# A change to a kernel

A Trainium2 kernel in raw Bass for eight cores. Each change is traced through the code before it is run; then its result is given, and at the end why.

## The inputs

From the reference program:

~~~python
kernel_name = 'mk_seq_postln_d1_jaxref_1024_c28d5e'
def setup_inputs(seed: int = 0):
    np.random.seed(seed)
    _w = jnp.asarray
    def _L0_attn_setup():
        import jax, jax.numpy as jnp
        import numpy as np
        DIM = 1024
        B, S = (4, 4096)
        key = jax.random.key(seed)
        ks = jax.random.split(key, 8)
        scale = 1.0 / np.sqrt(DIM)
        x = jax.random.normal(ks[0], (B, S, DIM), dtype=jnp.float32)
        Wk = jax.random.normal(ks[1], (DIM, DIM), dtype=jnp.float32) * scale
        Wv = jax.random.normal(ks[2], (DIM, DIM), dtype=jnp.float32) * scale
        Wr = jax.random.normal(ks[3], (DIM, DIM), dtype=jnp.float32) * scale
        Wo = jax.random.normal(ks[4], (DIM, DIM), dtype=jnp.float32) * scale
        time_decay = jax.random.normal(ks[5], (DIM,), dtype=jnp.float32) * 0.01 - 5.0
        time_first = jax.random.normal(ks[6], (DIM,), dtype=jnp.float32) * 0.01
        return {'x': x, 'Wk': Wk, 'Wv': Wv, 'Wr': Wr, 'Wo': Wo, 'time_decay': time_decay, 'time_first': time_first}
    _L0_attn_in = _L0_attn_setup()
    def _L0_ffn_setup():
        import jax, jax.numpy as jnp
        import numpy as np
        IN_F = 1024
        OUT_F = 1024
        N_EXPERTS = 8
        TOP_K = 2
        key = jax.random.key(seed)
        ks = jax.random.split(key, 5)
        scale_in = 1.0 / np.sqrt(IN_F)
        x = jax.random.normal(ks[0], (4, 2048, IN_F), dtype=jnp.float32)
        W_experts = jax.random.uniform(ks[1], (N_EXPERTS, OUT_F, IN_F), jnp.float32, -scale_in, scale_in)
        b_experts = jax.random.uniform(ks[2], (N_EXPERTS, OUT_F), jnp.float32, -scale_in, scale_in)
        W_router = jax.random.uniform(ks[3], (N_EXPERTS, IN_F), jnp.float32, -scale_in, scale_in)
        b_router = jax.random.uniform(ks[4], (N_EXPERTS,), jnp.float32, -scale_in, scale_in)
        return {'x': x, 'W_experts': W_experts, 'b_experts': b_experts, 'W_router': W_router, 'b_router': b_router}
    _L0_ffn_in = _L0_ffn_setup()
    _d = {
        "L0_attn_x": _L0_attn_in["x"],
        "L0_attn_Wk": _L0_attn_in["Wk"],
        "L0_attn_Wv": _L0_attn_in["Wv"],
        "L0_attn_Wr": _L0_attn_in["Wr"],
        "L0_attn_Wo": _L0_attn_in["Wo"],
        "L0_attn_time_decay": _L0_attn_in["time_decay"],
        "L0_attn_time_first": _L0_attn_in["time_first"],
        "L0_ffn_W_experts": _L0_ffn_in["W_experts"],
        "L0_ffn_b_experts": _L0_ffn_in["b_experts"],
        "L0_ffn_W_router": _L0_ffn_in["W_router"],
        "L0_ffn_b_router": _L0_ffn_in["b_router"],
    }
    _x0 = _d["L0_attn_x"]
    _d["L0_attn_x"] = jax.random.normal(jax.random.fold_in(jax.random.key(seed), 1), (8, 2048, 1024), dtype=_x0.dtype)
    del _x0
    return _d
~~~

## The kernel

This version passes the check below. Parts that the changes do not touch are left out, as marked.

~~~python
import numpy as np
import concourse.bass as bass
import concourse.mybir as mybir
from concourse.bass_utils import run_bass_kernel_spmd
from contextlib import ExitStack
F32 = mybir.dt.float32
BF16 = mybir.dt.bfloat16
I32 = mybir.dt.int32
AF = mybir.ActivationFunctionType
ALU = mybir.AluOpType
AX = mybir.AxisListType
T = 2048
D = 1024
DC = 8
NE = 8
NCH = 4
TT = 16
GT = (8, 5, 3)
G0 = (0, 8, 13)
EARLY = 9
NT = 39
REACH = (23, 33, NT)
TD = 11
TL = 3
EPS = 1e-5
W0 = 16512
SEQ = [(c, ec) for c in (0, 1) for ec in range(DC)] + [(2, ec) for ec in range(5)]
# ... lines 28 to 30 left out
POS = {unit: u for u, unit in enumerate(SEQ)}
def build_nc():
    nc = bass.Bass("TRN2", target_bir_lowering=False)
    xh = nc.dram_tensor("xh", [NCH, 4, 128, 1024], F32, kind="ExternalInput").ap()
    xt = nc.dram_tensor("xt", [T, D], F32, kind="ExternalInput").ap()
    wp = nc.dram_tensor("wp", [DC, 3, 128, 1024], F32, kind="ExternalInput").ap()
    wo = nc.dram_tensor("wo", [D, D], F32, kind="ExternalInput").ap()
    we = nc.dram_tensor("we", [NE, D, D], F32, kind="ExternalInput").ap()
    wrt = nc.dram_tensor("wrt", [128, DC * NE], F32, kind="ExternalInput").ap()
    brt = nc.dram_tensor("brt", [128, NE], F32, kind="ExternalInput").ap()
    bex = nc.dram_tensor("bex", [NE, D], F32, kind="ExternalInput").ap()
    td = nc.dram_tensor("td", [128, DC], F32, kind="ExternalInput").ap()
    tf = nc.dram_tensor("tf", [128, DC], F32, kind="ExternalInput").ap()
    out = nc.dram_tensor("out", [T, D], F32, kind="ExternalOutput").ap()
    xs_d = nc.dram_tensor("xs_d", [NT * 128, D], BF16).ap()
    ys_d = nc.dram_tensor("ys_d", [NT * 128, D], BF16).ap()
    with ExitStack() as outer:
        def osb(name, shape, dt=F32, st=outer):
            return st.enter_context(nc.sbuf_tensor(name, shape, dt))
        def sem(name):
            return outer.enter_context(nc.semaphore(name))
# ... lines 52 to 54 left out
        W = [osb(f"W{dc}", [128, NE * 1024], BF16) for dc in range(DC)]
# ... lines 56 to 127 left out
        psR = outer.enter_context(nc.psum_tensor("psR", [128, 512], F32))
        psY = outer.enter_context(nc.psum_tensor("psY", [128, 1024], F32))
        with ExitStack() as q1:
            psT = q1.enter_context(nc.psum_tensor("psT", [128, 1024], BF16))
        psB = outer.enter_context(nc.psum_tensor("psB", [128, 512], F32))
        with ExitStack() as q2:
            psP = [q2.enter_context(nc.psum_tensor(f"psP{i}", [128, 512], F32)) for i in range(4)]
        pr = [outer.enter_context(nc.psum_tensor(f"pr{i}", [128, 1024], F32)) for i in range(2)]
# ... lines 136 to 143 left out
        d_zero = sem("d_zero")
        d_sc = [sem(f"d_sc{g}") for g in range(3)]
        d_xs = [sem(f"d_xs{i}") for i in range(5)]
        d_ys = [sem(f"d_ys{i}") for i in range(3)]
# ... lines 148 to 155 left out
        pe_v, pe_k, pe_r = sem("pe_v"), sem("pe_k"), sem("pe_r")
        v_ev, kv_done, th_ev, attn_done = sem("v_ev"), sem("kv_done"), sem("th_ev"), sem("attn_done")
        dve_step, act_step = sem("dve_step"), sem("act_step")
        pe_y, y_done, ln_done, x1_done = sem("pe_y"), sem("y_done"), sem("ln_done"), sem("x1_done")
# ... lines 160 to 167 left out
        def xcol(c, dc):
            o = 7 * 1024 + dc % 2 * 512
            return W[c % 2 * 4 + dc // 2][:, o:o + 512]
        def group(i):
            return (i >= G0[1]) + (i >= G0[2])
        def obuf(i):
            return psY if i < 11 else pr[i % 2]
        def fbuf(j):
            return pr[j % 2] if j < 8 else ring[(j - 8) % 3]
        def wcol(ec, kind, dc):
            n = ec * 3 + kind
            o = (4 + n // 8) * 1024 + dc * 128
            return W[n % 8][:, o:o + 128]
        def dcol_of(i, k):
            o = ((i - TD) * 2 + k) * 128
            return X1[:, o:o + 128]
        block = outer.enter_context(nc.Block())
        @block.gpsimd
        def _(g):
            def xpiece(c, i, s):
                g.dma_start(out=W[c % 2 * 4 + i][:, 7 * 1024:8 * 1024], in_=xh[c, i, :, :]).then_inc(s, 16)
            def wblock(ec, kind):
                n = ec * 3 + kind
                o = (4 + n // 8) * 1024
                g.dma_start(out=W[n % 8][:, o:o + 1024], in_=wp[ec, kind, :, :]).then_inc(d_w[n], 16)
            def expert(e, dcs=range(DC)):
                for dc in dcs:
                    g.dma_start(out=W[dc][:, e * 1024:(e + 1) * 1024],
                                in_=we[e, dc * 128:(dc + 1) * 128, :]).then_inc(d_we[e], 16)
            xpiece(0, 0, d_x0[0])
            wblock(0, 0)
            for i in range(1, 4):
                xpiece(0, i, d_x0[i])
            wblock(0, 1)
            wblock(0, 2)
            g.iota(iota_c[:], [[1, 128]], base=0, channel_multiplier=-1)
            g.iota(eidx[:], [[1, NE]], base=-64, channel_multiplier=0, allow_small_or_imprecise_dtypes=True)
            g.iota(kthr[:, 0:16], [[1, 16]], base=1, channel_multiplier=0, allow_small_or_imprecise_dtypes=True)
            g.iota(kthr[:, 16:32], [[1, 16]], base=0, channel_multiplier=0, allow_small_or_imprecise_dtypes=True)
            g.iota(jidx[:], [[1, NT]], base=0, channel_multiplier=0,
                   allow_small_or_imprecise_dtypes=True).then_inc(iota_done, 1)
            for ec in range(1, DC):
                for kind in range(3):
                    wblock(ec, kind)
            for i in range(4):
                xpiece(1, i, d_x[1])
            g.dma_start(out=wob[:].rearrange("p (dc o) -> p dc o", dc=DC),
                        in_=wo.rearrange("(dc p) o -> p dc o", p=128)).then_inc(d_wo, 16)
            g.dma_start(out=wrt_sb[:], in_=wrt[:, :]).then_inc(d_wrt, 16)
            g.wait_ge(pe_r, 8)
            for i in range(4):
                xpiece(2, i, d_x[2])
            expert(0)
            expert(1)
            g.wait_ge(pe_r, 16)
            for i in range(4):
                xpiece(3, i, d_x[3])
            expert(2)
            expert(3, range(7))
            def scatter(tiles, s):
                for t in tiles:
                    for k in range(2):
                        g.indirect_dma_start(
                            out=xs_d,
                            out_offset=bass.IndirectOffsetOnAxis(ap=slot[:, k * TT + t:k * TT + t + 1], axis=0),
                            in_=X1[:, t * 1024:(t + 1) * 1024], in_offset=None).then_inc(s, 16)
            def over_block(n):
                g.wait_ge((pe_v, pe_k, pe_r)[n % 3], POS[3, n // 3] + 1)
                expert(4 + n // 8, (n % 8,))
            for n in range(9):
                over_block(n)
            g.wait_ge(pe_r, POS[2, 7] + 1)
            expert(7, range(4))
            g.wait_ge(d_zero, 16)
            expert(3, (7,))
            for n in range(9, 15):
                over_block(n)
            g.wait_ge(slot_done, 1)
            g.wait_ge(x1_done, GT[0])
            scatter(range(0, 2), d_sc[0])
            for n in range(15, 18):
                over_block(n)
            scatter(range(2, 4), d_sc[0])
            for n in range(18, 21):
                over_block(n)
            scatter(range(4, 6), d_sc[0])
            for n in range(21, 24):
                over_block(n)
            g.wait_ge(pe_r, 32)
            expert(7, range(4, 8))
            scatter(range(6, 8), d_sc[0])
            for grp in (1, 2):
                g.wait_ge(slot_done, grp + 1)
                g.wait_ge(x1_done, G0[grp] + GT[grp])
                scatter(range(G0[grp], G0[grp] + GT[grp]), d_sc[grp])
                if grp == 1:
                    g.wait_ge(pe_rt, TT)
                    g.dma_start(out=bexb[:], in_=bex[:, :]).then_inc(d_bex, 16)
            def gather(t, k, dst, s):
                g.indirect_dma_start(
                    out=dst[:], out_offset=None, in_=ys_d[0:REACH[group(t)] * 128, :],
                    in_offset=bass.IndirectOffsetOnAxis(ap=slot[:, k * TT + t:k * TT + t + 1], axis=0)
                ).then_inc(s, 16)
            def stored(grp):
                for i in range(3):
                    g.wait_ge(d_ys[i], 16 * len(range(i, REACH[grp], 3)))
            stored(0)
            for t in range(TT - TL):
                if t == G0[1]:
                    stored(1)
                if t == 2:
                    g.wait_ge(bia_done, TT)
                if t >= 3:
                    g.wait_ge(z_done, t - 2)
                gather(t, 0, g1b[t % 3], d_g1[t % 3])
                gather(t, 1, g2b[t % 3], d_g2[t % 3])
            stored(2)
            for t in range(TT - TL, TT):
                gather(t, 0, gt[t - TT + TL][0], d_gt[t - TT + TL])
                gather(t, 1, gt[t - TT + TL][1], d_gt[t - TT + TL])
        @block.tensor
        def _(t):
            te_reg = t.alloc_register("te_reg")
            def unit(u):
                c, ec = SEQ[u]
                for kind in range(3):
                    done = (pe_v, pe_k, pe_r)[kind]
                    n = 3 * u + kind
                    if c == 0:
                        t.wait_ge(d_w[ec * 3 + kind], 16)
                    if c and ec == 0 and kind == 0:
                        t.wait_ge(d_x[c], 64)
                    if n >= 4:
                        t.wait_ge((v_ev, kv_done, th_ev)[(n - 4) % 3], (n - 4) // 3 + 1)
                    for dc in range(DC):
                        if n == 0 and dc % 2 == 0:
                            t.wait_ge(d_x0[dc // 2], 16)
                        ins = t.matmul(psP[n % 4][:, :], wcol(ec, kind, dc), xcol(c, dc),
                                       start=(dc == 0), stop=(dc == DC - 1))
                    ins.then_inc(done, 1)
            def omm(i):
                c = i // 4
                ps = obuf(i)
                if i == 0:
                    t.wait_ge(d_wo, 16)
                if i == 11:
                    t.wait_ge(v_ev, 32)
                    t.wait_ge(kv_done, 32)
                    t.wait_ge(th_ev, 32)
                if 1 <= i <= 10:
                    t.wait_ge(y_done, i)
                if i >= 13:
                    t.wait_ge(y_done, i - 1)
                for dc in range(DC):
                    t.wait_ge(attn_done, POS[c, dc] + 1)
                    for h in range(2):
                        ins = t.matmul(ps[:, h * 512:(h + 1) * 512],
                                       X1[:, i * 1024 + dc * 128:i * 1024 + (dc + 1) * 128],
                                       wob[:, dc * 1024 + h * 512:dc * 1024 + (h + 1) * 512],
                                       start=(dc == 0), stop=(dc == DC - 1))
                ins.then_inc(pe_y, 1)
            def otr(i):
                t.wait_ge(x1_done, i + 1)
                if i == 0:
                    t.wait_ge(consts_done, 1)
                else:
                    t.wait_ge(x1T_ev, i)
                for dc in range(DC):
                    ins = t.transpose(psT[:, dc * 128:(dc + 1) * 128],
                                      X1[:, i * 1024 + dc * 128:i * 1024 + (dc + 1) * 128], ident[:])
                ins.then_inc(pe_tp, 1)
            def ort(i):
                t.wait_ge(x1T_ev, i + 1)
                if i == 0:
                    t.wait_ge(d_wrt, 16)
                if i == 8:
                    t.wait_ge(slot_done, 1)
                if i == G0[2]:
                    t.wait_ge(lg_done, 2)
                for dc in range(DC):
                    ins = t.matmul(psR[:, i * 8:(i + 1) * 8], x1T[:, dc * 128:(dc + 1) * 128],
                                   wrt_sb[:, dc * 8:(dc + 1) * 8], start=(dc == 0), stop=(dc == DC - 1))
                ins.then_inc(pe_rt, 1)
            def rank(grp):
                nt = GT[grp]
                n, o = nt * 8, 128
                t.wait_ge(sel_done, grp + 1)
                if grp:
                    t.wait_ge(slot_done, grp)
                ps = psY if grp else psR
                if grp == 1:
                    t.wait_ge(y_done, 11)
                t.matmul(ps[:, o:o + n], low_q[:], selb[:, 0:n], start=True, stop=False)
                t.matmul(ps[:, o:o + n], sum_q[:], incb[:, 0:n], start=False, stop=True)
                t.matmul(ps[:, 256:264], sum_q[:], bass.AP(incb, nt - 1, [[64, 128], [nt, 8]]),
                         start=True, stop=True).then_inc(pe_rank, 1)
            def fmm(j):
# ... lines 365 to 382 left out
                for dc in range(DC):
                    if j < 3 and dc == 4:
                        ort(13 + j)
                    if j < 2 and dc == 4:
                        otr(14 + j)
                    if j == 4 and dc == 4:
                        rank(2)
                    if 11 <= j < 15 and dc == 4:
                        bias(2 * j - 22)
# ... lines 392 to 399 left out
                    for dc in range(DC):
                        t.free_register(t.to_reg(v * 2 + (W0 + dc * 16384)))
                    t.free_register(t.to_reg(v * 2))
                t.free_register(t.to_reg(col + 512))
                t.free_register(t.to_reg(col))
            def gtr(b):
                t.wait_ge(gate_done, (1, 3)[b])
                if b == 0:
                    t.wait_ge(x1T_ev, TT)
                else:
                    t.wait_ge(bia_done, 8)
                for k in range(8):
                    i = b * 8 + k
                    grp = group(i)
                    nt = GT[grp]
                    src = bass.AP(gd[grp], i - G0[grp], [[gd[grp].shape[1], 128], [nt, 8]])
                    ins = t.transpose(psT[0:8, k * 128:(k + 1) * 128], src, ident[:])
                ins.then_inc(pe_gt, 1)
            def bias(i):
                t.wait_ge(gT_ev, i // 8 + 1)
                if i == 0:
                    t.wait_ge(d_bex, 16)
                    t.wait_ge(slot_done, 3)
                else:
                    t.wait_ge(bia_done, i)
                for h, ps in ((0, psB), (1, psR)):
                    ins = t.matmul(ps[:, :], gT[:, i % 8 * 128:(i % 8 + 1) * 128], bexb[:, h * 512:(h + 1) * 512],
                                   start=True, stop=True)
                ins.then_inc(pe_bia, 1)
            def total(i):
                n = i - TD
                t.wait_ge(bia_done, TT)
                if n < 3:
                    t.wait_ge(yb_ev, NT - 2 + n)
                else:
                    t.wait_ge(o_done, i - 2)
                for h in range(2):
                    hs = slice(h * 512, (h + 1) * 512)
                    t.matmul(fbuf(NT + n)[:, hs], ident[:], X1[:, i * 1024 + h * 512:i * 1024 + (h + 1) * 512],
                             start=True, stop=False)
            def add(i):
                n = i - TD
                t.wait_ge(dg_done, n + 1)
                if i < TT - TL:
                    t.wait_ge(d_g1[i % 3], 16 * (i // 3 + 1))
                    t.wait_ge(d_g2[i % 3], 16 * (i // 3 + 1))
                    got = (g1b[i % 3], g2b[i % 3])
                else:
                    t.wait_ge(d_gt[i - TT + TL], 32)
                    got = gt[i - TT + TL]
                for k in range(2):
                    for h in range(2):
                        hs = slice(h * 512, (h + 1) * 512)
                        ins = t.matmul(fbuf(NT + n)[:, hs], dcol_of(i, k), got[k][:, hs], start=False, stop=(k == 1))
                ins.then_inc(pe_sum, 1)
            for u in range(24):
                unit(u)
                if u in (10, 12, 14, 16):
                    i = u // 2 - 5
                    if i >= 2:
                        ort(i - 2)
                    if i:
                        otr(i - 1)
                    omm(i)
                if u == 17:
                    ort(2)
                    omm(4)
                    otr(3)
                if u in (19, 21, 23):
                    i = u // 2 - 4
                    ort(i - 2)
                    otr(i - 1)
                    omm(i)
            unit(24)
            ort(6)
            otr(7)
            unit(25)
            ort(7)
            unit(26)
            unit(27)
            omm(8)
            unit(28)
            rank(0)
            unit(29)
            otr(8)
            omm(9)
            unit(30)
            ort(8)
            unit(31)
            otr(9)
            omm(10)
            ort(9)
            omm(11)
            otr(10)
            omm(12)
            ort(10)
            otr(11)
            omm(13)
            ort(11)
            otr(12)
            omm(14)
            ort(12)
            otr(13)
            omm(15)
            t.wait_ge(y_done, 11)
            for k in range(16):
                t.matmul(psY[:, 0:512], ident[:], wob[:, 0:512], start=True, stop=True)
            for j in range(NT):
                fmm(j)
                if j == 0:
                    rank(1)
                if j == 5:
                    gtr(0)
                if 11 <= j < 15:
                    bias(2 * j - 21)
                if j == 15:
                    gtr(1)
                if 17 <= j < 21:
                    bias(2 * j - 25)
            for i in range(TD, TD + 3):
                total(i)
            add(TD)
            add(TD + 1)
            for k in range(28):
                t.matmul(psB[:, :], ident[:], X1[:, TD * 1024:TD * 1024 + 512], start=True, stop=True)
            add(TD + 2)
            for i in range(TD + 3, TT):
                total(i)
                add(i)
        @block.vector
        def _(v):
            nstep = 0
            def step(ins):
                nonlocal nstep
                nstep += 1
                ins.then_inc(dve_step, 1)
                v.wait_ge(dve_step, nstep)
            def ts(o, i, s1, op0, s2=None, op1=None):
                if op1 is None:
                    return v.tensor_scalar(out=o, in0=i, scalar1=s1, scalar2=None, op0=op0)
                return v.tensor_scalar(out=o, in0=i, scalar1=s1, scalar2=s2, op0=op0, op1=op1)
            def tt(o, a, b, op):
                return v.tensor_tensor(out=o, in0=a, in1=b, op=op)
            def unit(u):
                c, ec = SEQ[u]
                b = u % 2
                v.wait_ge(v_ev, u + 1)
                v.wait_ge(pe_k, u + 1)
                if u:
                    v.wait_ge(attn_done, u)
                tt(kv[:], psP[(3 * u + 1) % 4][:, :], vb[b][:], ALU.mult).then_inc(kv_done, 1)
                if c == 0:
                    v.memset(st[:, 0:1], 0.0)
                else:
                    v.tensor_copy(out=st[:, 0:1], in_=carry[:, ec:ec + 1])
                v.wait_ge(kv_done, u + 1)
                step(v.tensor_tensor_scan(out=st[:, 1:513], data0=bass.AP(dcol, ec, [[DC, 128], [0, 512]]),
                                          data1=kv[:], initial=0.0 if c == 0 else carry[:, ec:ec + 1],
                                          op0=ALU.mult, op1=ALU.add))
                if c < NCH - 1:
                    v.tensor_copy(out=carry[:, ec:ec + 1], in_=st[:, 512:513])
                step(v.scalar_tensor_tensor(out=kv[:], in0=kv[:], scalar=eucol[:, ec:ec + 1],
                                            in1=st[:, 0:512], op0=ALU.mult, op1=ALU.add))
                v.wait_ge(th_ev, u + 1)
                v.scalar_tensor_tensor(
                    out=bass.AP(X1, c * 4096 + ec * 128, [[TT * 1024, 128], [1024, 4], [1, 128]]),
                    in0=th[b][:].rearrange("p (i t) -> p i t", i=4), scalar=1.0,
                    in1=kv[:].rearrange("p (i t) -> p i t", i=4),
                    op0=ALU.add, op1=ALU.mult).then_inc(attn_done, 1)
            def moments(src, k, mv, neg, done):
                b = k % 2
                v.bn_stats(out=bns[:, b * 12:b * 12 + 6], in_=src[:, 0:512])
                step(v.bn_stats(out=bns[:, b * 12 + 6:b * 12 + 12], in_=src[:, 512:1024]))
                step(v.bn_aggr(out=mv[:, 2 * k:2 * k + 2], in_=bns[:, b * 12:b * 12 + 12]))
                ts(neg[:, k:k + 1], mv[:, 2 * k:2 * k + 1], -1.0, ALU.mult).then_inc(done, 1)
            def norm(i):
                ps = obuf(i)
                y = xr[i % 3]
                v.wait_ge(pe_y, i + 1)
                v.wait_ge(d_xr[i % 3], 16 * (i // 3 + 1))
                tt(y[:], ps[:, :], y[:], ALU.add).then_inc(y_done, 1)
                v.wait_ge(y_done, i + 1)
                moments(y, i, mv1, neg1, ln_done)
            def views(grp):
                nt = GT[grp]
                def et(buf, o=0):
                    return bass.AP(buf, o, [[buf.shape[1], 128], [nt, 8], [1, nt]])
                def te_(buf, o=0):
                    return bass.AP(buf, o, [[buf.shape[1], 128], [1, nt], [nt, 8]])
                def per_tile(buf):
                    return bass.AP(buf, G0[grp], [[buf.shape[1], 128], [0, 8], [1, nt]])
                def per_exp(buf, o=0):
                    return bass.AP(buf, o, [[buf.shape[1], 128], [1, 8], [0, nt]])
                return nt, et, te_, per_tile, per_exp
            def pairs(grp, src):
                nt = GT[grp]
                n = nt * 8
                both = bass.AP(rf, G0[grp], [[2 * TT, 128], [TT, 2], [1, nt]])
                step(tt(rcc[:, 0:2 * n].rearrange("p (k n) -> p k n", k=2),
                        oh[grp][:].rearrange("p (k n) -> p k n", k=2),
                        bass.AP(src, 0, [[src.shape[1], 128], [0, 2], [1, n]]), ALU.mult))
                step(v.reduce_sum(out=both, in_=bass.AP(rcc, 0, [[128, 128], [n, 2], [1, nt], [nt, 8]]), axis=AX.X))
                return both
            def top2(grp):
                nt, et, te_, per_tile, per_exp = views(grp)
                t0 = G0[grp]
                own = slice(t0, t0 + nt)
                n = nt * 8
                o = oh[grp]
                v.wait_ge(pe_rt, t0 + nt)
                tt(et(lg[grp]), bass.AP(psR, t0 * 8, [[512, 128], [1, 8], [8, nt]]), per_exp(brt_sb),
                   ALU.add).then_inc(lg_done, 1)
                v.wait_ge(lg_done, grp + 1)
                for k, src, m in ((0, lg[grp], mx1), (1, rcb, mx2)):
                    if k:
                        step(v.scalar_tensor_tensor(out=rcb[:, 0:n], in0=o[:, 0:n], scalar=-1e30,
                                                    in1=lg[grp][:, 0:n], op0=ALU.mult, op1=ALU.add))
                    step(v.reduce_max(out=m[:, own], in_=te_(src), axis=AX.X))
                    step(tt(et(rca), et(src), per_tile(m), ALU.is_equal))
                    step(tt(et(rca), et(rca), per_exp(eidx), ALU.mult))
                    step(v.tensor_reduce(out=rf[:, own], in_=te_(rca), axis=AX.X, op=ALU.min))
                    step(tt(et(o, k * n), et(rca), per_tile(rf), ALU.is_equal))
                step(tt(selb[:, 0:n], o[:, 0:n], o[:, n:2 * n], ALU.add))
                v.tensor_tensor_scan(out=incb[:, 0:n], data0=seg[grp][:, 0:n], data1=selb[:, 0:n],
                                     initial=0.0, op0=ALU.mult, op1=ALU.add).then_inc(sel_done, 1)
            def slots(grp):
                nt, et, te_, per_tile, per_exp = views(grp)
                n = nt * 8
                here = slice(grp * 8, grp * 8 + 8)
                new = slice(8 + grp * 8, 16 + grp * 8)
                v.wait_ge(pe_rank, grp + 1)
                ps = psY if grp else psR
                rk = bass.AP(ps, 128, [[ps.shape[1], 128], [nt, 8], [1, nt]])
                if grp == 0:
                    v.wait_ge(attn_done, 29)
                    cmp3 = cmpA[:, 0:256].rearrange("p (e k) -> p e k", e=8)
                    step(tt(cmp3, bass.AP(psR, 256, [[512, 128], [1, 8], [0, 32]]),
                            bass.AP(kthr, 0, [[32, 128], [0, 8], [1, 32]]), ALU.is_ge))
                    step(v.reduce_sum(out=nfull[:], in_=cmp3[:, :, 0:16], axis=AX.X))
                    step(v.reduce_sum(out=ceil[:, 0:8], in_=cmp3[:, :, 16:32], axis=AX.X))
                    v.tensor_copy(out=segs[:, 0:8], in_=nfull[:])
                    step(tt(segs[:, 8:16], ceil[:, 0:8], nfull[:], ALU.subtract))
                    step(v.tensor_tensor_scan(out=cend[:, 0:16], data0=one32[:, 0:16], data1=segs[:, 0:16],
                                              initial=0.0, op0=ALU.mult, op1=ALU.add))
                    step(tt(cbeg[:, 0:16], cend[:, 0:16], segs[:, 0:16], ALU.subtract))
                    step(tt(tsm[:], cbeg[:, 8:16], nfull[:], ALU.subtract))
                    step(tt(delt[:, 0:8], tsm[:], cbeg[:, 0:8], ALU.subtract))
                    step(tt(et(rcb), rk, per_exp(nfull), ALU.is_ge))
                    step(tt(et(rcb), et(rcb), per_exp(delt), ALU.mult))
                    step(tt(et(rca), rk, per_exp(cbeg), ALU.add))
                    step(tt(rca[:, 0:n], rca[:, 0:n], rcb[:, 0:n], ALU.add))
                else:
                    last = slice(grp * 8 - 8, grp * 8)
                    step(tt(cnts[:, here], ps[:, 256:264], cnts[:, last], ALU.add))
                    cmp3 = cmpB[:, 0:128].rearrange("p (e k) -> p e k", e=8)
                    step(tt(cmp3, bass.AP(cnts, grp * 8, [[3 * NE, 128], [1, 8], [0, 16]]),
                            bass.AP(kthr, 16, [[32, 128], [0, 8], [1, 16]]), ALU.is_ge))
                    step(v.reduce_sum(out=ceil[:, here], in_=cmp3, axis=AX.X))
                    step(tt(segs[:, new], ceil[:, here], ceil[:, last], ALU.subtract))
                    step(v.tensor_tensor_scan(out=cend[:, new], data0=one32[:, 0:8], data1=segs[:, new],
                                              initial=cend[:, 7 + grp * 8:8 + grp * 8], op0=ALU.mult, op1=ALU.add))
                    step(tt(cbeg[:, new], cend[:, new], segs[:, new], ALU.subtract))
                    step(tt(delt[:, here], cbeg[:, new], ceil[:, last], ALU.subtract))
                    step(tt(delt[:, here], delt[:, here], tsm[:], ALU.subtract))
                    if grp == 2:
                        step(tt(delt[:, here], delt[:, here], delt[:, last], ALU.subtract))
                    step(tt(et(rcd), rk, per_exp(cnts, grp * 8 - 8), ALU.add))
                    step(tt(et(rca), et(rcd), per_exp(tsm), ALU.add))
                    for b in range(grp):
                        step(tt(et(rcb), et(rcd), per_exp(ceil, b * 8), ALU.is_ge))
                        step(tt(et(rcb), et(rcb), per_exp(delt, b * 8 + 8), ALU.mult))
                        step(tt(rca[:, 0:n], rca[:, 0:n], rcb[:, 0:n], ALU.add))
                both = pairs(grp, rca)
                if grp == 0:
                    v.tensor_copy(out=cnts[:, 0:8], in_=psR[:, 256:264])
                ts(bass.AP(slot, G0[grp], [[2 * TT, 128], [TT, 2], [1, nt]]), both, 128.0,
                   ALU.mult).then_inc(slot_done, 1)
            def experts(j0, j1, ns):
                js = slice(j0, j1)
                nj = j1 - j0
                cmpb = cmpA if j0 == 0 else cmpB
                cj = bass.AP(cmpb, 0, [[cmpb.shape[1], 1], [ns, nj], [1, ns]])
                step(tt(cj, bass.AP(jidx, j0, [[NT, 1], [1, nj], [0, ns]]),
                        bass.AP(cend, 0, [[32, 1], [0, nj], [1, ns]]), ALU.is_ge))
                step(v.reduce_sum(out=tec[:, js], in_=cj, axis=AX.X))
                step(ts(tec[:, js], tec[:, js], ns - 1.0, ALU.min))
                for k in range(ns - 8, 0, -8):
                    step(ts(teh[:, js], tec[:, js], float(k), ALU.is_ge, -8.0, ALU.mult))
                    step(tt(tec[:, js], tec[:, js], teh[:, js], ALU.add))
                ts(te[:, js], tec[:, js], 1024.0, ALU.mult).then_inc(te_done, 1)
            def below(grp):
                nt, et, te_, per_tile, per_exp = views(grp)
                tt(et(rca), et(lg[grp]), per_tile(mx1), ALU.subtract).then_inc(dl_done, 1)
            def gates(grp):
                nt, et, te_, per_tile, per_exp = views(grp)
                own = slice(G0[grp], G0[grp] + nt)
                n = nt * 8
                v.wait_ge(ex_done, grp + 1)
                step(v.reduce_sum(out=den[:, own], in_=te_(rcb), axis=AX.X))
                step(v.reciprocal(out=den[:, own], in_=den[:, own]))
                step(tt(et(rcb), et(rcb), per_tile(den), ALU.mult))
                both = pairs(grp, rcb)
                v.tensor_copy(out=bass.AP(gate, G0[grp], [[2 * TT, 128], [TT, 2], [1, nt]]), in_=both)
                tt(gd[grp][:, 0:n], rcc[:, 0:n], rcc[:, n:2 * n], ALU.add).then_inc(gate_done, 1)
            def bias(i):
                v.wait_ge(pe_bia, i + 1)
                if i in G0:
                    grp = G0.index(i)
                    v.wait_ge(d_sc[grp], 32 * GT[grp])
                for h, ps in ((0, psB), (1, psR)):
                    o = i * 1024 + h * 512
                    ins = tt(X1[:, o:o + 512], ps[:, :], X1[:, o:o + 512], ALU.add)
                ins.then_inc(bia_done, 1)
            def combine(i):
                zi = z[i % 3]
                if i >= 3:
                    v.wait_ge(d_out[i % 3], 16 * (i // 3))
                if i == 0:
                    v.wait_ge(bia_done, TT)
                v.wait_ge(d_g1[i % 3], 16 * (i // 3 + 1))
                v.scalar_tensor_tensor(out=zi[:], in0=g1b[i % 3][:], scalar=gate[:, i:i + 1],
                                       in1=X1[:, i * 1024:(i + 1) * 1024],
                                       op0=ALU.mult, op1=ALU.add).then_inc(z1_done, 1)
                v.wait_ge(z1_done, i + 1)
                v.wait_ge(d_g2[i % 3], 16 * (i // 3 + 1))
                v.scalar_tensor_tensor(out=zi[:], in0=g2b[i % 3][:], scalar=gate[:, TT + i:TT + i + 1], in1=zi[:],
                                       op0=ALU.mult, op1=ALU.add).then_inc(z_done, 1)
                v.wait_ge(z_done, i + 1)
                moments(zi, i, mv2, neg2, ln2_done)
            def diagonals(i):
                for k in range(2):
                    ins = ts(dcol_of(i, k), ident[:], gate[:, k * TT + i:k * TT + i + 1], ALU.mult)
                ins.then_inc(dg_done, 1)
            v.memset(sum_q[:], 1.0 / 128)
            v.memset(one32[:], 1.0)
            v.memset(eps[:], EPS)
            for g in range(3):
                v.memset(seg[g][:], 1.0)
            v.memset(W[7][:, 3 * 1024:4 * 1024], 0.0).then_inc(zero_done, 1)
            step(v.memset(carry[:], 0.0))
            for g in range(3):
                v.memset(bass.AP(seg[g], 0, [[seg[g].shape[1], 128], [GT[g], 8]]), 0.0)
            v.wait_ge(iota_done, 1)
            ts(kthr[:, 16:32], kthr[:, 16:32], 1.0 / 128, ALU.add)
            ts(ident[:], iota_c[:], 0.0, ALU.is_equal)
            ts(low_q[:], iota_c[:], 0.0, ALU.is_le, -1.0 / 128, ALU.mult).then_inc(consts_done, 1)
            v.wait_ge(decay_done, 1)
            for u in range(32):
                if u == POS[3, 0]:
                    v.wait_ge(d_small, 48)
                unit(u)
                if u in (10, 12, 14, 16):
                    norm(u // 2 - 5)
                if u in (17, 19, 21, 23):
                    norm(u // 2 - 4)
                if u == 26:
                    top2(0)
                if u == 27:
                    norm(8)
                if u == 28:
                    slots(0)
                if u == 29:
                    norm(9)
                    experts(0, EARLY, 8)
                    below(0)
                if u == 30:
                    gates(0)
            for i in range(10, 15):
                norm(i)
            top2(1)
            norm(15)
            slots(1)
            top2(2)
            slots(2)
            experts(EARLY, NT, 32)
            for grp in (1, 2):
                below(grp)
                gates(grp)
            for i in range(TT):
                bias(i)
            for i in range(TD):
                combine(i)
                if i == 3:
                    for k in range(TD, TT):
                        diagonals(k)
            for i in range(TD, TT):
                v.wait_ge(pe_sum, i - TD + 1)
                moments(fbuf(NT + i - TD), i, mv2, neg2, ln2_done)
        @block.scalar
        def _(s):
            nstep = 0
            def step(ins):
                nonlocal nstep
                nstep += 1
                ins.then_inc(act_step, 1)
                s.wait_ge(act_step, nstep)
            s.preload_act_table_set("exp_and_others")
            s.wait_ge(d_small, 48)
            s.activation(out=lam[:], in_=td_sb[:], func=AF.Exp).then_inc(lam_done, 1)
            s.wait_ge(lam_done, 1)
            s.activation(out=dcol[:], in_=lam[:], func=AF.Exp, scale=-1.0)
            s.activation(out=eucol[:], in_=tf_sb[:], func=AF.Exp).then_inc(decay_done, 1)
            s.wait_ge(consts_done, 1)
            def vcopy(u):
                s.wait_ge(pe_v, u + 1)
                if u >= 2:
                    s.wait_ge(kv_done, u - 1)
                s.activation(out=vb[u % 2][:], in_=psP[3 * u % 4][:, :], func=AF.Copy,
                             scale=0.5).then_inc(v_ev, 1)
            def rgate(u):
                s.wait_ge(pe_r, u + 1)
                if u >= 2:
                    s.wait_ge(attn_done, u - 1)
                s.activation(out=th[u % 2][:], in_=psP[(3 * u + 2) % 4][:, :], func=AF.Tanh,
                             scale=0.5).then_inc(th_ev, 1)
            def scale_shift(i, mv, neg, rs, nm, lc):
                step(s.activation(out=lnv[:, lc + i:lc + i + 1], in_=mv[:, 2 * i + 1:2 * i + 2], func=AF.Ln, bias=eps[:, 0:1]))
                step(s.activation(out=rs[:, i:i + 1], in_=lnv[:, lc + i:lc + i + 1], func=AF.Exp, scale=-0.5))
                step(s.activation(out=nm[:, i:i + 1], in_=neg[:, i:i + 1], func=AF.Identity, scale=rs[:, i:i + 1]))
            def apply(i):
                s.wait_ge(ln_done, i + 1)
                scale_shift(i, mv1, neg1, rs1, nm1, 0)
                s.activation(out=X1[:, i * 1024:(i + 1) * 1024], in_=xr[i % 3][:], func=AF.Identity,
                             scale=rs1[:, i:i + 1], bias=nm1[:, i:i + 1]).then_inc(x1_done, 1)
                if i + 3 < TT:
                    s.wait_ge(x1_done, i + 1)
                    s.dma_start(out=xr[i % 3][:], in_=xt[(i + 3) * 128:(i + 4) * 128, :]).then_inc(d_xr[i % 3], 16)
            def x1t(i):
                s.wait_ge(pe_tp, i + 1)
                if i:
                    s.wait_ge(pe_rt, i)
                s.copy(out=x1T[:], in_=psT[:, :]).then_inc(x1T_ev, 1)
            def ysb(j):
                s.wait_ge(pe_fm, j + 1)
                if j == 0:
                    s.wait_ge(x1_done, TT)
                if j >= 3:
                    s.wait_ge(d_ys[j % 3], 16 * (j // 3))
                s.copy(out=yb[j % 3][:], in_=fbuf(j)[:, :]).then_inc(yb_ev, 1)
            def store(i):
                s.wait_ge(o_done, i + 1)
                s.dma_start(out=out[i * 128:(i + 1) * 128, :], in_=z[i % 3][:]).then_inc(d_out[i % 3], 16)
            def final(i):
                s.wait_ge(ln2_done, i + 1)
                scale_shift(i, mv2, neg2, rs2, nm2, TT)
                dst = z[i % 3] if i < TD else zt[i - TD]
                src = z[i % 3] if i < TD else fbuf(NT + i - TD)
                s.activation(out=dst[:], in_=src[:, :], func=AF.Identity,
                             scale=rs2[:, i:i + 1], bias=nm2[:, i:i + 1]).then_inc(o_done, 1)
                if i < TD:
                    store(i)
            def ex(grp):
                n = GT[grp] * 8
                s.wait_ge(dl_done, grp + 1)
                s.activation(out=rcb[:, 0:n], in_=rca[:, 0:n], func=AF.Exp).then_inc(ex_done, 1)
            def gtc(b):
                s.wait_ge(pe_gt, b + 1)
                s.copy(out=gT[:], in_=psT[0:8, :]).then_inc(gT_ev, 1)
            def applied(i):
                s.preload_act_table_set("natural_log_exp_and_others")
                apply(i)
                s.preload_act_table_set("exp_and_others")
            for u in range(32):
                vcopy(u)
                if u in (13, 15, 17):
                    x1t(u // 2 - 6)
                if u in (18, 20, 22, 24):
                    x1t(u // 2 - 6)
                if u in (11, 13, 15, 17):
                    applied(u // 2 - 5)
                if u in (18, 20, 22, 24):
                    applied(u // 2 - 5)
                if u == 25:
                    x1t(7)
                if u == 30:
                    x1t(8)
                if u in (28, 30):
                    applied(u // 2 - 6)
                if u == 30:
                    ex(0)
                rgate(u)
            s.preload_act_table_set("natural_log_exp_and_others")
            x1t(9)
            for i in range(10, 14):
                apply(i)
                x1t(i)
            apply(14)
            apply(15)
            x1t(14)
            x1t(15)
            nf = 0
            for j in range(NT):
                ysb(j)
                if j in (6, 7):
                    ex(j - 5)
                if j in (5, 15):
                    gtc((j - 5) // 10)
                if j in (27, 28, 30, 31, 32, 34, 35, 36, 38):
                    final(nf)
                    nf += 1
            for i in range(nf, TT):
                final(i)
        @block.sync
        def _(sy):
            sy.dma_start(out=td_sb[:], in_=td[:, :]).then_inc(d_small, 16)
            sy.dma_start(out=tf_sb[:], in_=tf[:, :]).then_inc(d_small, 16)
            sy.dma_start(out=brt_sb[:], in_=brt[:, :]).then_inc(d_small, 16)
            sy.wait_ge(pe_r, 7)
            for i in range(3):
                sy.dma_start(out=xr[i][:], in_=xt[i * 128:(i + 1) * 128, :]).then_inc(d_xr[i], 16)
            sy.wait_ge(pe_r, 10)
            sy.wait_ge(zero_done, 1)
            sy.dma_start(out=xs_d[EARLY * 128:NT * 128, :].rearrange("(j p) d -> p j d", p=128),
                         in_=bass.AP(W[7], 3 * 1024, [[NE * 1024, 128], [0, NT - EARLY], [1, 1024]])
                         ).then_inc(d_zero, 16)
            def load(j):
                if j == 0:
                    sy.wait_ge(attn_done, 32)
                    sy.wait_ge(d_sc[0], 32 * GT[0])
                if j == EARLY:
                    sy.wait_ge(d_sc[1], 32 * GT[1])
                    sy.wait_ge(d_sc[2], 32 * GT[2])
                if j >= 5:
                    sy.wait_ge(pe_fm, j - 4)
                sy.dma_start_transpose(out=xsT[j % 5][:].rearrange("p (dc n) -> p dc n", dc=DC),
                                       in_=xs_d[j * 128:(j + 1) * 128, :]).then_inc(d_xs[j % 5], 16)
            for j in range(5):
                load(j)
# ... lines 928 to 939 left out
_NC_CACHE = None
def kernel(L0_attn_x, L0_attn_Wk, L0_attn_Wv, L0_attn_Wr, L0_attn_Wo,
# ... lines 942 to 944 left out
    B = L0_attn_x.shape[0]
    assert L0_attn_x.shape == (8, T, D)
    def blocks(w):
        return np.asarray(w, np.float32).reshape(DC, 128, DC, 128).transpose(0, 3, 2, 1).reshape(DC, 128, 1024)
# ... lines 949 to 967 left out
    if _NC_CACHE is None:
        _NC_CACHE = build_nc()
# ... lines 970 to 973 left out
~~~

## The check

Each version is built for the chip and then run in the instruction-level simulator with its race detector on. The run must end, and the outputs must be finite and agree with the reference within bounds. A version can fail by a data race, a semaphore race, a deadlock, NaN or inf, wrong values, a read of memory that it has not written, or a refusal by the build. The simulator fills memory that was never written with NaN and refuses most reads of bytes that still belong to an earlier tile.

## Change 1, to the kernel above

~~~diff
--- before.py
+++ after.py
@@ -240,22 +240,19 @@
             expert(7, range(4))
             g.wait_ge(d_zero, 16)
             expert(3, (7,))
-            for n in range(9, 15):
-                over_block(n)
             g.wait_ge(slot_done, 1)
             g.wait_ge(x1_done, GT[0])
-            scatter(range(0, 2), d_sc[0])
-            for n in range(15, 18):
-                over_block(n)
-            scatter(range(2, 4), d_sc[0])
-            for n in range(18, 21):
+            scatter(range(0, 4), d_sc[0])
+            for n in range(9, 12):
                 over_block(n)
             scatter(range(4, 6), d_sc[0])
-            for n in range(21, 24):
+            for n in range(12, 15):
+                over_block(n)
+            scatter(range(6, 8), d_sc[0])
+            for n in range(15, 24):
                 over_block(n)
             g.wait_ge(pe_r, 32)
             expert(7, range(4, 8))
-            scatter(range(6, 8), d_sc[0])
             for grp in (1, 2):
                 g.wait_ge(slot_done, grp + 1)
                 g.wait_ge(x1_done, G0[grp] + GT[grp])
@@ -452,7 +449,7 @@
                         hs = slice(h * 512, (h + 1) * 512)
                         ins = t.matmul(fbuf(NT + n)[:, hs], dcol_of(i, k), got[k][:, hs], start=False, stop=(k == 1))
                 ins.then_inc(pe_sum, 1)
-            for u in range(24):
+            for u in range(26):
                 unit(u)
                 if u in (10, 12, 14, 16):
                     i = u // 2 - 5
@@ -461,25 +458,22 @@
                     if i:
                         otr(i - 1)
                     omm(i)
-                if u == 17:
-                    ort(2)
-                    omm(4)
-                    otr(3)
-                if u in (19, 21, 23):
-                    i = u // 2 - 4
-                    ort(i - 2)
-                    otr(i - 1)
-                    omm(i)
-            unit(24)
-            ort(6)
-            otr(7)
-            unit(25)
-            ort(7)
+                if u in (17, 18, 19, 20):
+                    ort(u - 15)
+                    omm(u - 13)
+                    otr(u - 14)
+                if u == 21:
+                    ort(6)
+                if u == 22:
+                    otr(7)
+                if u == 23:
+                    ort(7)
+                if u == 25:
+                    rank(0)
             unit(26)
             unit(27)
             omm(8)
             unit(28)
-            rank(0)
             unit(29)
             otr(8)
             omm(9)
@@ -750,14 +744,14 @@
                 unit(u)
                 if u in (10, 12, 14, 16):
                     norm(u // 2 - 5)
-                if u in (17, 19, 21, 23):
-                    norm(u // 2 - 4)
+                if u in (17, 18, 19, 20):
+                    norm(u - 13)
+                if u == 24:
+                    top2(0)
                 if u == 26:
-                    top2(0)
+                    slots(0)
                 if u == 27:
                     norm(8)
-                if u == 28:
-                    slots(0)
                 if u == 29:
                     norm(9)
                     experts(0, EARLY, 8)
@@ -863,13 +857,13 @@
                 vcopy(u)
                 if u in (13, 15, 17):
                     x1t(u // 2 - 6)
-                if u in (18, 20, 22, 24):
-                    x1t(u // 2 - 6)
+                if u in (18, 19, 20, 21):
+                    x1t(u - 15)
                 if u in (11, 13, 15, 17):
                     applied(u // 2 - 5)
-                if u in (18, 20, 22, 24):
-                    applied(u // 2 - 5)
-                if u == 25:
+                if u in (18, 19, 20, 21):
+                    applied(u - 14)
+                if u == 23:
                     x1t(7)
                 if u == 30:
                     x1t(8)
~~~

### Trace

**Step 1. The hunks, in order.**
- gpsimd: `slot_done`/`x1_done` waits now come before `over_block(9)`. Scatters are regrouped as 0-3, 4-5 and 6-7, with over_blocks 9-11, 12-14 and 15-23 around them. Touches W, slot, X1, xs_d, d_sc[0], d_we.
- tensor: `omm(4..7)` move to u = 17, 18, 19, 20, with `ort(2..5)` and `otr(3..6)`. `ort(6)`, `otr(7)`, `ort(7)` go to 21, 22, 23. `rank(0)` goes from after unit(28) to after unit(25). Touches psY, psT, psR, pe_y, pe_tp, pe_rt, pe_rank.
- vector: `norm(4..7)` at u = 17..20, `top2(0)` at 24 instead of 26, `slots(0)` at 26 instead of 28.
- scalar: `x1t(3..6)` and `applied(4..7)` at u = 18..21, `x1t(7)` at 23.

**Step 2. gpsimd: can the earlier waits stall something needed upstream?**
`g.wait_ge(slot_done, 1)` now precedes over_blocks 9-23 and `expert(7, range(4, 8))`. These load expert weights over the projection blocks. Their increments go to d_we, which no printed line before fmm waits on, and slots(0) does not need them. The x pieces (d_x[2], d_x[3]) are issued earlier, so units do not depend on them. The scatter total is 4+2+2 = 8 tiles, two DMAs each, giving 8*32 = 256 = `32 * GT[0]`. The over_block waits per n are unchanged and 9..23 are still all covered. No cycle arises as long as slot_done reaches 1. Zeroing stays ordered by `g.wait_ge(d_zero, 16)`, still ahead of the first scatter.

**Step 3. tensor u = 17 and 18: does the faster pace meet its waits?**
At u = 17, `ort(2)` wants x1T_ev 3: x1t(2) runs on scalar at u = 17, after vcopy(17). `omm(4)` wants y_done 4, from norm(3) at vector u = 16. `otr(3)` wants x1_done 4, from applied(3) at scalar u = 17, and x1T_ev 3.
At u = 18, `ort(3)` wants x1T_ev 4: x1t(3) at scalar u = 18 waits pe_tp 4 (otr(3)) and pe_rt 3 (ort(2)), both already issued. `omm(5)` wants y_done 5, from norm(4) at vector u = 17. `otr(4)` wants x1_done 5, from applied(4) at scalar u = 18, which wants ln_done 5 from norm(4). vcopy(18) wants only pe_v 19, from unit(18). Closed: every source precedes its waiter around the three engines.

**Step 4. tensor u = 20 to 25.**
omm(7) at 20 needs attn_done up to POS[1,7]+1 = 16, and y_done 7 from norm(6) at vector u = 19. otr(6) at 20 needs x1_done 7 from applied(6) at scalar u = 20. ort(6) at 21 needs x1t(6) at scalar u = 21. otr(7) at 22 needs x1_done 8 from applied(7) at scalar u = 21, fed by norm(7) at vector u = 20. ort(7) at 23 needs x1t(7) at scalar u = 23, whose pe_tp 8 came at tensor u = 22. These are satisfied.

**Step 5. xr ring.**
norm(7) reads xr[1] under d_xr[1] >= 48. That load is issued by apply(4) at scalar u = 18, after x1_done 5 is waited. norm(5) and norm(6) likewise follow apply(2) and apply(3). The rotation is still waited for before each overwrite and read.

**Step 6. vector top2(0) at u = 24 and rank(0) after unit(25).**
top2(0) waits pe_rt 8, from ort(7) at tensor u = 23. lg_done and sel_done follow on the vector queue. rank(0) waits `sel_done` 1, set by the vector engine after its unit(24), which needs PE unit(24), issued earlier. PE therefore passes, pe_rank becomes 1, and units 26 onward issue. The psR writes of rank(0) come after sel_done, hence after the psR read behind lg_done; no bank conflict appears.

**Step 7. vector slots(0) at u = 26: are its own waits met there?**
First `v.wait_ge(pe_rank, grp + 1)` passes by step 6. Then, under `if grp == 0`, the diff leaves `v.wait_ge(attn_done, 29)` untouched. Who increments attn_done? The last instruction of vector `unit(u)`, `.then_inc(attn_done, 1)`, once per unit. By u = 26 units 0..26 have been issued, so the count can be at most 27. Units 27 and 28, which would bring it to 28 and 29, stand behind this wait on the same vector instruction stream. Before the change slots(0) came after unit(28), so 29 was exactly reached.

Does another engine add to attn_done? Tensor, scalar, gpsimd and sync only wait on it in the printed code. The omitted part of fmm lies after all units on the tensor queue, and the omitted sync lines follow loads; `load(0)` itself waits `attn_done, 32`. No printed line supplies the missing two.

**Step 8. What the stall does to the others.**
The vector stream holds at 27 of 29. kv_done stays at 27. PE unit u has n = 3u+kind and waits on entry n-4. For u = 28, kind 2, n = 86 gives n-4 = 82: kind 1, 82//3+1 = 28, so kv_done 28, which never comes. PE stops in unit(28). Even before that, omm(8) at u = 27 needs only attn_done for c = 2, and y_done 8 from norm(7), so it does not rescue anything. gpsimd waits for ever on `slot_done` 1, and sync on attn_done 32. Nothing breaks the wait, since it depends only on its own stream.

**Step 9. Anything met earlier that would be reported first?**
The moved sections before u = 26 keep their semaphore edges (steps 3 to 6). The new gpsimd scatter is never reached. The memory that the 29 guards (cmpA's allocation is left out) is never touched, because the wait holds first.

**Step 10. Weighing.**
The one fault found is certain on every schedule: a vector self-wait for 29 with only 27 available. The ordering of the moved units otherwise looks sound. The forecast is that the run stops in a deadlock.

Verdict before the run: it deadlocks (chance of passing: 2 in 100).

### Result

The version deadlocked.

~~~text
DeadlockException: Deadlock detected!
simulate(): machine quiescent with 5 timeline(s) still parked — deadlock:
  Core 0: DVE waits for an instruction of its own.
  Core 0: DVE is stuck at I-4927 (EventSemaphore, just before kernel.py:536): attn_done (Sem182) is 27 and must be >= 29. DVE I-4970 (TensorScalarPtr, kernel.py:558) would add 1, but comes 43 instructions after this wait, on the same engine; 4 more instructions would add to it.
  Core 0: PE is stuck at I-1527 (EventSemaphore, just before kernel.py:302): kv_done (Sem180) is 27 and must be >= 28. DVE I-4962 (TensorTensor, kernel.py:536) would add 1, but comes 35 instructions after I-4927, where DVE is stuck; 4 more instructions would add to it.
  Core 0: ACT is stuck at I-5828 (EventSemaphore, just before kernel.py:810): ln_done (Sem187) is 8 and must be >= 9. DVE I-4980 (TensorScalarPtr, kernel.py:533) would add 1, but comes 53 instructions after I-4927, where DVE is stuck; 7 more instructions would add to it.
  Core 0: PL is stuck at I-151 (EventSemaphore, just before kernel.py:230): slot_done (Sem195) is 0 and must be >= 1. DVE I-4958 (TensorScalarPtr, kernel.py:533) would add 1, but comes 31 instructions after I-4927, where DVE is stuck; 2 more instructions would add to it.
  Core 0: SP is stuck at I-6238 (EventSemaphore, just before kernel.py:918): attn_done (Sem182) is 27 and must be >= 32. DVE I-4970 (TensorScalarPtr, kernel.py:558) would add 1, but comes 43 instructions after I-4927, where DVE is stuck; 4 more instructions would add to it.
~~~

## Trying a fix

Step 7 found this: DVE, after unit(26), holds attn_done at 27 of 29. The PE, ACT, PL and SP lines follow from it. The repair must still wait for the latest attention instruction before cmpA is written; with slots(0) moved, that count is 27.

~~~diff
--- before.py
+++ after.py
@@ -626,5 +626,5 @@
                 rk = bass.AP(ps, 128, [[ps.shape[1], 128], [nt, 8], [1, nt]])
                 if grp == 0:
-                    v.wait_ge(attn_done, 29)
+                    v.wait_ge(attn_done, 27)
                     cmp3 = cmpA[:, 0:256].rearrange("p (e k) -> p e k", e=8)
                     step(tt(cmp3, bass.AP(psR, 256, [[512, 128], [1, 8], [0, 32]]),
~~~

Units 0 to 26 supply 27 increments, so slots(0) proceeds and releases units 27 onward. The risk is the omitted allocation of cmpA: storage shared with kv or st is likely safe, and th[0] also, because applied(8) waits for norm(8) before rgate(28) writes it. Storage needed by unit 27 or 28 would fail. The scatter path, not yet run, has its slot_done, x1_done and d_zero waits, so a pass is likely. Chance of passing: 85 in 100.

The patched version passed the check.

The pass confirms that 27 can be met and that the regrouped scatters run through (the patched version was not run on a chip). It cures the fault and gives up no printed part of the change. "must still wait for the latest attention instruction before cmpA is written" is not shown: `cmpA`'s allocation is left out, so what 27 protects, and the forecast's cases of shared storage, are guesses.

## Why change 1 failed

A wait holds the instructions behind it on its engine, so its count must be reachable without anything that stands behind it there; the deadlock message shows this rule. Before change 1, `slots(0)` stood after `unit(28)`, whose last instruction brought `attn_done` to exactly 29. The Trainium skill's PSUM page calls the VectorE queue strict FIFO, so a chip should hang as well (not run).

The trace in hindsight. The forecast was right; steps 7 and 8 decided it. One false detail in step 7: "Tensor, scalar, gpsimd and sync only wait on it"; no printed gpsimd line names `attn_done`. The finding stands, since none of these increments it. Step 3 has another: `vcopy(18)` does not want "only pe_v 19", since `s.wait_ge(kv_done, u - 1)` also makes it wait for `kv_done` 17, which Vector `unit(16)` has already given, so that step's conclusion holds. Step 2 has a third: of the loads it names, `expert(7, range(4, 8))` does not go over projection blocks but over the columns from 7 * 1024 in `W[4]` to `W[7]`, where `xpiece` puts the x pieces of odd chunks; its finding about the waits does not rest on that. Steps 7 and 9 touched left-out lines (fmm, sync, `cmpA`); the message counts five later adders, and Vector units 27 to 31 account for exactly five, which settles the missing-increment doubt. The patched version's pass settles the simulator side of steps 2 to 6.

To carry over. When a block moves earlier in an engine's stream, recount every constant wait inside it: the increments that the same engine has already issued at the new place, with those that other engines can give without anything from behind the wait, must reach the count.
